# A change to a kernel

A Trainium2 kernel in raw Bass. Each change is traced through the code before it is run; then its result is given, and at the end why.

## The inputs

From the reference program:

~~~python
kernel_name = 'mk_gnn_resnorm_d4_gnn_r8_260f5a'
~~~

The reference program's inputs, by name, type and shape:

~~~text
x: float32 [1250, 512]
src: int32 [21250]
dst: int32 [21250]
edge_attr_4: float32 [21250, 4]
edge_attr_8: float32 [21250, 8]
L0_gnn_W_gat: float32 [512, 512]
L0_gnn_att_src: float32 [8, 64]
L0_gnn_att_dst: float32 [8, 64]
L0_gnn_gat_bias: float32 [512]
L0_gnn_bn_gamma: float32 [512]
L0_gnn_bn_beta: float32 [512]
L0_gnn_W_skip: float32 [512, 512]
L0_gnn_b_skip: float32 [512]
L1_gnn_W_up0: float32 [128, 128]
L1_gnn_W_up1: float32 [128, 128]
L1_gnn_W_mlp1: float32 [8, 64]
L1_gnn_W_mlp2: float32 [64, 64]
L1_gnn_W_mlp3: float32 [64, 64]
L1_gnn_W_mlp4: float32 [64, 512]
L1_gnn_W_out0: float32 [256, 128]
L1_gnn_W_out1: float32 [256, 128]
L2_gnn_W: float32 [512, 512]
L2_gnn_a: float32 [1024, 1]
L2_gnn_base_w: float32 [512, 512]
L2_gnn_spline_w: float32 [512, 512, 8]
L3_gnn_w: float32 [512, 1024]
~~~

## The kernel

This version passes the check below. Parts that the changes do not touch are left out, as marked.

~~~python
import numpy as np
import concourse.bass as bass
from concourse import mybir
from contextlib import ExitStack
N, D, E = 1250, 512, 21250
H, C = 8, 64
MUL, HID = 128, 64
NP, NB = 125, 10
KT = D // 128
EC = E // NP
GT = 4
GS = GT * 128
G = (E + NB * (GS - 1)) // GS
# ... lines 14 to 22 left out
NSPL = 8
# ... lines 24 to 35 left out
NBK = 2 * NB
NPAIR = NT // 2
WP = 4
SKIP0 = 3
NQ = 4
NDG = G // 2
# ... lines 42 to 47 stand in the diff
assert NP * NB == N and NP * EC == E and ROUNDS * SB == EC and ROUNDS % 2 == 1
class Chain:
    def __init__(self, eng, sem):
        self.eng, self.sem, self.n, self.i, self.per, self.at = eng, sem, 0, None, 0, 0
    def link(self, ins):
        ins.then_inc(self.sem, 1)
        self.at += 1
        if self.i is None:
            self.n, self.at = self.n + self.at, 0
            self.eng.wait_ge(self.sem, self.n)
        else:
            self.eng.wait_ge(self.sem, self.i * self.per + (self.n + self.at))
# ... lines 60 to 64 left out
        self.i, self.per, self.at = i, per, 0
    def leave(self, times):
        assert self.at == self.per, (self.at, self.per)
        self.n += times * self.per
        self.i, self.at = None, 0
def build(nc, a, out):
    f32, i32, u32 = mybir.dt.float32, mybir.dt.int32, mybir.dt.uint32
    f32r = mybir.dt.float32r
    i16 = mybir.dt.int16
    bf16, f16, u16 = mybir.dt.bfloat16, mybir.dt.float16, mybir.dt.uint16
    ALU = mybir.AluOpType
    ACT = mybir.ActivationFunctionType
    X = mybir.AxisListType.X
    ctx = ExitStack()
    with ctx:
        def sb(name, shape, dt=f32):
            return ctx.enter_context(nc.sbuf_tensor(name, shape, dt))
        def dram(name, shape, dt=f32):
            return nc.dram_tensor(name, shape, dt, kind="Internal").ap()
        def sem(name):
            return ctx.enter_context(nc.semaphore(name))
        recs = dram("recs", (128 * NT, RW))
        as_rows = dram("as_rows", (2 * H, N))
        uv_rows = dram("uv_rows", (2 * H, N))
        den_rows = dram("den_rows", (H, N))
# ... lines 90 to 96 stand in the diff
        cnt_s = sb("cnt_s", [NP, NB, N], u16)
        gld = sb("gld", [128, 2, TP * RW])
        gpk = sb("gpk", [1, 2, G // 2], i32)
# ... lines 100 to 108 left out
        upper = sb("upper", [128, 128])
        ones = sb("ones", [128, 192])
        iota_src = sb("iota_src", [128, N], f16)
        iota_dst = sb("iota_dst", [128, NP], f32)
# ... lines 113 to 123 stand in the diff
            words = size if dt in (f32, f32r, i32, u32) else (size + 1) // 2
            assert off + words <= ARENA
            v = arena[:shape[0], off:off + words]
            if dt != f32:
                v = v.bitcast(dt)
            if len(shape) == 3:
                v = v.rearrange("p (a b) -> p a b", a=shape[1])
            if len(shape) == 4:
                v = v.rearrange("p (a b c) -> p a b c", a=shape[1], b=shape[2])
            return v
        PS = ctx.enter_context(nc.psum_tensor("PS", [128, 8, 512], f32))
# ... lines 135 to 141 left out
        pos = nxt([NP, EC], u32)
# ... lines 143 to 145 left out
        tot, base = nxt([NP, NBK]), nxt([NP, NBK])
# ... lines 147 to 149 left out
        assert o[0] <= 12000
        b_rows = at(12000, [128, D])
        xT = at(13000, [128, KT, N])
        w_gat, w_skip = at(18000, [128, KT, D]), at(20048, [128, KT, D])
        att_d = at(22096, [128, KT, 2 * H])
        wgT = at(26000, [128, KT, D])
        h_sb = at(23120, [NP, NB, D])
        wa = sb("wa", [128, KT, 32])
        rows4 = cnt_s[:, 2:4, :].rearrange("p a n -> p (a n)").bitcast(f32)
        blk_i, dl_i = at(12520, [NP, EC], i32), at(12790, [NP, EC], i32)
        blk_e = at(12700, [NP, EC], f16)
        mask_e = cnt_s[:].rearrange("p b n -> p (b n)")[:, 0:NDB * EC].rearrange("p (b e) -> p b e", b=NDB)
        cum_e = cnt_d[:, 0:NDB * EC].bitcast(f16).rearrange("p (b e) -> p b e", b=NDB)
        val_e = at(1020, [NP, NDB, EC], u16)
        mask_k, cum_k, val_k = at(1020, [NP, NBK, EC], u16), at(2720, [NP, NBK, EC], f16), at(4420, [NP, NBK, EC], u16)
# ... lines 165 to 214 left out
        ring = at(10240, [128, 2 * GT, D])
        xT1 = at(14336, [128, KT, N])
        xup_st = at(19500, [NP, 2, D])
# ... lines 218 to 225 left out
        gidx = sb("gidx", [128, 2, TP], u32)
# ... lines 227 to 229 left out
        t2, e2 = at(15000, [NP, 2, HB * NP]), at(23000, [NP, 2, HB * NP])
        wa2 = sb("wa2", [128, KT, 32])
        rows4b = at(0, [128, N])
        w_l2, w2T = at(26976, [128, KT, D]), at(20600, [128, KT, D])
# ... lines 234 to 242 left out
        w_sp = at(12500, [128, 2, KT * D])
        basis_at = [at(o, [128, KT * HB * NP]) for o in (27000, 5000)]
        silu_at = (basis_at[0], at(7500, [128, KT * HB * NP]))
# ... lines 246 to 256 stand in the diff
        s_asb_free = sem("s_asb_free")
        s_asb_in0 = sem("s_asb_in0")
        s_asb_in1 = sem("s_asb_in1")
# ... lines 260 to 281 left out
        s_fin_ok = sem("s_fin_ok")
# ... lines 283 to 318 left out
        s_p3_ok = sem("s_p3_ok")
# ... lines 320 to 373 left out
        s_wl2_in = sem("s_wl2_in")
# ... lines 375 to 381 left out
        s_xt_cp = sem("s_xt_cp")
        s_xt_ps = sem("s_xt_ps")
# ... lines 384 to 387 left out
        s_y1_cp = sem("s_y1_cp")
        s_y1_ps = sem("s_y1_ps")
        s_y2_cp = sem("s_y2_cp")
# ... lines 391 to 396 stand in the diff
        block = ctx.enter_context(nc.Block())
        NCH = -(-NDG // DGB) * 4
        def width(blk):
# ... lines 400 to 432 left out
        def bass_row(v, p):
            return v.rearrange("(a n) -> a n", a=1).to_broadcast([p, v.shape[0]])
        @block.sync
        def _(sp):
# ... lines 437 to 440 left out
            sp.dma_start(x_sb[:, HB:, :], a["x"].rearrange("(b p) n -> p b n", p=NP)[:, HB:, :]).then_inc(s_x_in1, 16)
# ... lines 442 to 465 left out
            def load_row(h):
                sp.dma_start(as_b[:, h % 2, :], as_rows[h:h + 1, :].to_broadcast([NP, N])).then_inc(s_asb_in0, 16)
# ... lines 468 to 480 left out
            for q in range(2):
                sp.dma_start(UV[:, 1, q, :], uv_rows[1 + q * H:2 + q * H, :].to_broadcast([NP, N])).then_inc(s_uv_in1, 16)
            with sp.Fori(0, H // 2 - 1) as i:
                for par in range(2):
                    sp.wait_ge(s_uv_free, i * 2 + (par + 3))
                    for q in range(2):
                        sp.dma_start(UV[:, par, q, :], uv_rows[bass.ds(i * 2 + (par + 2 + q * H), 1), :].to_broadcast([NP, N]))\
# ... lines 488 to 495 left out
            sp.dma_start(w_l2, kview(a["L2_gnn_W"])).then_inc(s_wl2_in, 16)
            sp.dma_start(a2r[:], a["L2_gnn_a"].rearrange("(r p) k -> r (p k)", p=128)).then_inc(s_wl2_in, 16)
            def load_h3(pair, par):
                sp.dma_start(h3[:, par, :], h3_rows[bass.ds(pair, 1), :, :].rearrange("q p n -> (q p) n"))\
                  .then_inc(s_h3_in0 if par == 0 else s_h3_in1, 16)
            def load_recs(pair, par):
                sp.dma_start(gld[:, par, :], recs.rearrange("(p i t) k -> i p (t k)", i=NDG, t=TP)
                             [bass.ds(pair, 1), :, :].rearrange("i p k -> (i p) k"))\
# ... lines 504 to 510 left out
            with sp.Fori(0, G // 4 - 1) as i:
# ... lines 512 to 518 left out
            def spline_weights(q, slot):
                sp.dma_start(w_sp[:, slot, :].rearrange("p (k n) -> p k n", k=KT),
                             spl[bass.ds(q, 1), :, :, :].rearrange("q p k n -> (q p) k n"))\
                  .then_inc(s_wsp_in0 if slot == 0 else s_wsp_in1, 16)
            spline_weights(0, 1)
# ... lines 524 to 529 stand in the diff
                    spline_weights(i * 2 + (par + 2), 1 - par)
            with sp.Fori(0, NSPL // 2) as i:
                for par in range(2):
                    sp.wait_ge(s_sp_free, i * 2 + (NSPL + par + 1))
                    spline_weights(i * 2 + par, 1 - par)
            wl3 = a["w_l3T"].rearrange("(q k p) n -> q p k n", p=128, q=2)
            sp.wait_ge(s_silu_ok, 3)
            sp.wait_ge(s_sv_ok, 2 * NSPL)
            sp.dma_start(w_near, wl3[1]).then_inc(s_wl2_in, 16)
# ... lines 539 to 544 stand in the diff
            sp.wait_ge(s_out_done, 16 * NB)
        @block.gpsimd
        def _(pool):
            pool.memset(upper[:], 1.0)
            pool.memset(ident[:], 0.0)
            pool.memset(ones[:], 1.0)
# ... lines 551 to 558 left out
            for r in range(4):
                pool.memset(w64[:, r:r + 1], float(64 ** r))
            for r in range(WP):
                pool.memset(w32[:, r:r + 1], float(32 ** r))
            pool.memset(gidx[:], 0).then_inc(s_const0, 1)
            pool.iota(iota_src[:], pattern=[[1, N]], base=0, channel_multiplier=0, allow_small_or_imprecise_dtypes=True)
            pool.iota(iota_dst[:], pattern=[[1, NP]], base=0, channel_multiplier=0, allow_small_or_imprecise_dtypes=True)
# ... lines 566 to 571 stand in the diff
            pool.affine_select(out=ident[:], in_=ident[:], compare_op=ALU.not_equal, fill=1.0, base=0,
                               pattern=[[-1, 128]], channel_multiplier=1).then_inc(s_consts, 1)
            pool.wait_ge(s_recs_clear, 16 * NQ)
            pool.wait_ge(s_rec_ok, 1)
            for c in range(EC):
                j, sent = c // SB, s_scattered0 if (c // SB) % 2 == 0 else s_scattered1
                if c % SB == 0 and j >= 2:
                    pool.wait_ge(sent, 16 * SB * (j // 2))
                    pool.nop(nofuse=True)
                pool.indirect_dma_start(out=recs, out_offset=bass.IndirectOffsetOnAxis(pos[:, c:c + 1], 0),
                                        in_=rec[:, c, :], in_offset=None).then_inc(sent, 16)
            for h in range(HROWS + 2, H):
                pool.wait_ge(s_asb_free, h + 1)
                pool.nop(nofuse=True)
                pool.dma_start(as_b[:, h % 2, :], as_rows[h:h + 1, :].to_broadcast([NP, N]))\
# ... lines 587 to 589 left out
            with pool.Fori(0, H // 2 - 1) as i:
                pool.wait_ge(s_head_free, i * 2 + 4)
                pool.nop(nofuse=True)
                for q in range(2):
                    pool.dma_start(den_rows[bass.ds(i * 2 + q, 1), :], drow[q * C:q * C + 1, :]).then_inc(s_den_io, 16)
                pool.wait_ge(s_den_io, i * 96 + 32)
                pool.nop(nofuse=True)
                pool.dma_start(dcol[:], den_rows[bass.ds(i * 2, 2), :].rearrange("h (p j) -> p h j", p=NP)).then_inc(s_den_io, 16)
                pool.wait_ge(s_rrow_ok, i + 1)
                pool.nop(nofuse=True)
                pool.dma_start(rec_rows[bass.ds(i * 2, 2), :].rearrange("h (p j) -> p h j", p=NP), rcol[:]).then_inc(s_den_io, 16)
                pool.wait_ge(s_den_io, i * 96 + 64)
                pool.wait_ge(s_norm_ok, i + 1)
                pool.nop(nofuse=True)
                for q in range(2):
                    pool.dma_start(rrow[q * C:(q + 1) * C, :], rec_rows[bass.ds(i * 2 + q, 1), :].to_broadcast([C, N]))\
                        .then_inc(s_den_io, 16)
            pool.wait_ge(s_head_free, H + 1)
            pool.nop(nofuse=True)
            pool.dma_start(den_rows[H - 2:H - 1, :], drow[0:1, :]).then_inc(s_den_io, 16)
            pool.wait_ge(s_den_io, DEN_IO + 16)
            pool.nop(nofuse=True)
            pool.dma_start(dcol[:, 0, :], den_rows[H - 2:H - 1, :].rearrange("h (p j) -> p (h j)", p=NP)).then_inc(s_den_io, 16)
            pool.wait_ge(s_rrow_ok, H // 2)
            pool.nop(nofuse=True)
# ... lines 615 to 617 left out
            pool.nop(nofuse=True)
            pool.dma_start(rrow[0:C, :], rec_rows[H - 2:H - 1, :].to_broadcast([C, N])).then_inc(s_den_io, 16)
            pool.wait_ge(s_pv_done, WR + H * NB)
            pool.memset(acc, 0.0).then_inc(s_acc_zero, 1)
            with pool.Fori(0, G // 4) as i:
                for par in range(2):
                    pool.wait_ge(s_gld_in0 if par == 0 else s_gld_in1, i * 16 + 16)
                    pool.nop(nofuse=True)
                    g3 = gld[:, par, :]
                    pool.wait_ge(s_sel_ok, i * (2 * TP) + (TP * par + TP))
                    pool.nop(nofuse=True)
                    pool.tensor_copy(gidx[:, par, :], g3.bitcast(u32).rearrange("p (t k) -> p t k", k=RW)[:, :, R_SRCI])
# ... lines 630 to 634 left out
                    pool.nop(nofuse=True)
                    for m in range(TP):
                        if m % 2 == 0:
                            pool.wait_ge(s_prod_ok, i * (2 * TP) + (TP * par + m + 2))
                            pool.nop(nofuse=True)
                        pool.indirect_dma_start(out=ring[:, m, :], out_offset=None, in_=xup,
# ... lines 641 to 648 stand in the diff
            def uv_transposes(src, nr, done, b0):
                for b in range(NB):
                    ins = t.transpose(PS[:nr, b0 + b // 4, (b % 4) * NP:(b % 4 + 1) * NP], src[:, b, 0:nr], ident[:NP, :NP])
# ... lines 652 to 654 left out
            t.matmul(PS[:NP, 1, 0:NDB], upper[:NP, :NP], tot_e[:], start=True, stop=True)
            t.matmul(PS[:, 1, 64:64 + NDB], ones[:NP, 0:128], tot_e[:], start=True, stop=True).then_inc(s_order_ps, 1)
            def count_order():
                pe.wait_ge(s_tot_ok, 2)
                t.matmul(PS[:NP, 0, 0:NBK], upper[:NP, :NP], tot, start=True, stop=True)
                t.matmul(PS[:, 0, 32:32 + NBK], ones[:NP, 0:128], tot, start=True, stop=True).then_inc(s_order_ps, 1)
# ... lines 661 to 669 left out
            def x_block(b):
                if b % HB == 0:
# ... lines 672 to 723 left out
            t.matmul(PS[:NBK, 3, 8:9], gbase[0:1, :], ones[0:1, 0:1], start=True, stop=True).then_inc(s_gc_ps, 1)
# ... lines 725 to 935 left out
            for b in range(NB + 3):
                if b == 5:
                    pe.wait_ge(s_wl2_in, 32)
# ... lines 939 to 1056 left out
            for hf in range(2):
                pe.wait_ge(s_uv2_in, 6 + 4 * (hf + 1))
                for k in range(NB):
                    pe.wait_ge(s_p2_ok, hf * NB + k + 1)
                    for f in range(2):
                        ins = agg_part(x_feat(k, f), 4 * hf + 2 * f, k, hf * HB * NP, (hf + 1) * HB * NP)
                        if k == NB - 1:
                            ins.then_inc(s_l2_agg, 1)
            def column_sums():
                pe.wait_ge(s_l2_cp, 4)
                pe.wait_ge(s_psum_ok, NB - 1)
                for q in range(3):
                    n0, n1 = q * 512, min(N, (q + 1) * 512)
                    ins = t.matmul(PS[:, 5 + q, 0:n1 - n0], ones[:NP, 0:128], Psum[:, n0:n1], start=True, stop=True)
# ... lines 1071 to 1081 left out
            def spline_product(half, b, k, lhs, w, first):
                return t.matmul(PS[:NP, y2_bank(half, b), :], lhs[:, (k * HB + b) * NP:(k * HB + b + 1) * NP],
                                w[:, k * D:(k + 1) * D], start=(first and k == 0), stop=False, skip_group_check=True)
            def spline_step(half, i, par):
                slot = 1 - par
                pe.wait_ge(s_wsp_in0 if slot == 0 else s_wsp_in1, i * 16 + 16 * (4 * half + 1))
                pe.wait_ge(s_basis_ok, i * 2 + (NSPL * half + par + 1))
                for b in range(HB):
# ... lines 1090 to 1092 left out
            pe.wait_ge(s_wl2_in, 48)
            pe.wait_ge(s_silu_ok, 1)
            for k in range(KT):
                if k == KT - 1:
                    pe.wait_ge(s_silu_ok, 2)
                for b in range(HB):
                    ins = spline_product(0, b, k, silu_at[0], base_w, True)
            ins.then_inc(s_sp_free, 1)
            with pe.Fori(0, NSPL // 2) as i:
                for par in range(2):
                    spline_step(0, i, par)
            pe.wait_ge(s_silu_ok, 3)
            for b in range(HB):
                if b == 3:
# ... lines 1107 to 1115 stand in the diff
                    pe.wait_ge(s_xt_cp, 3 * NB + b - 1)
                for k in range(KT):
                    ins = t.transpose(PS[:, 1 + b % 2, k * 128:k * 128 + NP], x_sb[:, b, k * 128:(k + 1) * 128], ident[:NP, :NP])
# ... lines 1119 to 1151 stand in the diff
            act.dma_start(x_sb[:, 0:HB, :], a["x"].rearrange("(b p) n -> p b n", p=NP)[:, 0:HB, :]).then_inc(s_x_in, 16)
            act.dma_start(w_gat, kview(a["L0_gnn_W_gat"])).then_inc(s_w0_in, 16)
            def ln_sqrt(layer, b):
                act.wait_ge(s_ln_var, (layer - 1) * NB + b + 1)
                A(rstd[:, b:b + 1], mv[:, b, 1:2], ACT.Sqrt, bias=epsc[:NP, :]).then_inc(s_ln_sd, 1)
            def evac_T(dst, done, copied, banks, n0, layer, then):
                if layer:
                    ln_sqrt(layer, 0)
                for b in range(NB):
                    if layer and b + 1 < NB:
                        ln_sqrt(layer, b + 1)
                    act.wait_ge(done, n0 + b + 1)
                    A(dst[:, :, b * NP:(b + 1) * NP],
                      PS[:, banks[b % 2], :].rearrange("p (k n) -> p k n", k=KT)[:, :, 0:NP], ACT.Copy).then_inc(copied, 1)
# ... lines 1166 to 1169 left out
            def evac_uv(dst, nr, b0, ok, done):
                act.wait_ge(done, 1)
                for q in range(3):
                    n0, n1 = q * 4 * NP, min(N, (q + 1) * 4 * NP)
                    ins = A(dst[:, n0:n1], PS[:nr, b0 + q, 0:n1 - n0], ACT.Copy)
                ins.then_inc(ok, 1)
            def scale_lanes(j):
# ... lines 1177 to 1179 left out
                for n in range(SB):
                    r, e, c = (j % SBUFS) * PR + n // 2, n % 2, j * SB + n
                    ins = A(lane_dl[:, r, :, e], lane_oh[:, r, :, e], ACT.Copy, scale=dl1[:, c:c + 1])
                ins.then_inc(s_lane_cp, 1)
            def gat_out(b):
                act.wait_ge(s_h_ps, b + 1)
                A(h_sb[:, b, :], PS[:NP, 6 + b % 2, :], ACT.Copy).then_inc(s_h_cp, 1)
            def w_transposed(c):
                act.wait_ge(s_wt_ps, c + 1)
                A(wgT[:, c, :], PS[:, 2 + c % 2, :], ACT.Copy).then_inc(s_wa_cp, 1)
            for b in range(NB):
                act.wait_ge(s_xt_ps, b + 1)
                A(xT[:, :, b * NP:(b + 1) * NP],
                  PS[:, 4 + b % 2, :].rearrange("p (k n) -> p k n", k=KT)[:, :, 0:NP], ACT.Copy).then_inc(s_xt_cp, 1)
            for b in range(HB):
# ... lines 1195 to 1199 left out
            A(wa[:, :, 0:2 * H], PS[:, 2, 0:KT * 2 * H].rearrange("p (k n) -> p k n", k=KT), ACT.Copy).then_inc(s_wa_cp, 1)
            for b in range(HB, NB - 2):
                gat_out(b)
            def quad_out(q, bank):
                n0, n1 = q * 512, min(N, (q + 1) * 512)
                act.wait_ge(s_r4_ps, q + 1)
                A(rows4[:, n0:n1], PS[:NP, bank, 0:n1 - n0], ACT.Copy).then_inc(s_r4_cp, 1)
            def rows_out(q):
                n0, n1 = q * 512, min(N, (q + 1) * 512)
                act.wait_ge(s_rows_ps, q + 1)
                A(rows16[:, n0:n1], PS[:2 * H, 2 + q % 2, 0:n1 - n0], ACT.Copy).then_inc(s_rows_cp, 1)
# ... lines 1211 to 1224 left out
            def counts_out(n):
# ... lines 1226 to 1229 left out
                A(cnt_ev[:, n % 3, :], psv, ACT.Copy).then_inc(s_cnt_left, 1)
            def skip_out(b):
                act.wait_ge(s_skip_ps, b + 1)
                A(x_sb[:, b, :], PS[:NP, 6 + b % 2, :], ACT.Copy).then_inc(s_skip_cp, 1)
            for n in range(NPAIR):
                counts_out(n)
                if n == 1:
                    act.wait_ge(s_cols_ps, 1)
                    A(sc[:].rearrange("p b n -> p (b n)"), PS[:NP, 6, 0:NB * 2 * H], ACT.Copy).then_inc(s_cols_cp, 1)
# ... lines 1239 to 1241 left out
            def cast_counts(b):
                if b >= 2:
                    act.wait_ge(s_cntt_ps, 3 * (b - 1))
                A(cnt_f[:, b % 2, :], cd[:, b, :], ACT.Copy).then_inc(s_cntf_ok, 1)
            act.wait_ge(s_cnt_flushed, NPAIR)
            cast_counts(0)
            for b in range(NB):
                if b + 1 < NB:
                    cast_counts(b + 1)
                for q in range(3):
                    u, j0, j1 = 3 * b + q, 4 * q, min(NB, 4 * q + 4)
                    act.wait_ge(s_cntt_ps, u + 1)
                    A(cnt_s[:, j0:j1, b * NP:(b + 1) * NP],
                      PS[:NP, 6 + u % 2, 0:(j1 - j0) * NP].rearrange("p (j n) -> p j n", n=NP), ACT.Copy).then_inc(s_cnts_cp, 1)
# ... lines 1256 to 1262 left out
            def feat_in(blk):
# ... lines 1264 to 1267 left out
                A(fT[:, blk % 2, 0:w], PS[:, 0, 0:w], ACT.Copy).then_inc(s_ft_cp, 1)
# ... lines 1269 to 1297 left out
            def rows_in(dst, n):
                for q in range(2):
                    for c in range(3):
                        n0, n1 = c * 4 * NP, min(N, (c + 1) * 4 * NP)
                        act.wait_ge(s_uvt2_ps, n + 3 * q + c + 1)
                        A(dst[:, q, n0:n1], PS[:NP, 3 * q + c, 0:n1 - n0], ACT.Copy).then_inc(s_uv2_in, 1)
# ... lines 1304 to 1358 left out
            def xup_out(b):
# ... lines 1360 to 1362 left out
                A(xup_st[:, b % 2, :], PS[:NP, 2 + b % 2, :], ACT.Copy, scale=float(MUL) ** -0.5).then_inc(s_xup_cp, 1)
                if b == 3:
                    act.wait_ge(s_wt_ps, KT + 2)
                    A(a2[:].rearrange("p q t -> p (q t)"), PS[:, 1, 0:2 * KT], ACT.Copy).then_inc(s_wa_cp, 1)
                if 4 <= b < 4 + KT:
                    act.wait_ge(s_wt_ps, KT + (b - 4) + 3)
                    A(w2T[:, b - 4, :], PS[:, b % 2, :], ACT.Copy).then_inc(s_wa_cp, 1)
            evac_T(xT1, s_xt_ps, s_xt_cp, (4, 5), NB, 1, xup_out)
            act.wait_ge(s_wt_ps, 2 * KT + 3)
            A(wa2[:, :, 0:2], PS[:, 5, 0:KT * 2].rearrange("p (k n) -> p k n", k=KT), ACT.Copy).then_inc(s_wa_cp, 1)
            act.wait_ge(s_w1_in, 16 * 6)
            A(w_o0[:, 1, :], w_o0[:, 1, :], ACT.Copy, scale=3.0 ** -0.5).then_inc(s_wo_ok, 1)
# ... lines 1375 to 1387 left out
            def x2_in(b):
                act.wait_ge(s_xt_ps, 2 * NB + b + 1)
                A(xT2[:, :, b * NP:(b + 1) * NP],
                  PS[:, 6 + b % 2, :].rearrange("p (k n) -> p k n", k=KT)[:, :, 0:NP], ACT.Copy).then_inc(s_xt_cp, 1)
            m5 = msgT.rearrange("p (h j) (b n) -> p h j b n", h=2, n=DB)
            def msg_in(b):
                for h in range(2):
                    act.wait_ge(s_mt_ps, 2 * b + h + 1)
                    A(m5[:, h, :, 4 * b:4 * b + 4, :].rearrange("p j b n -> p b j n"),
                      PS[:, 2 * (b % 2) + h, :].rearrange("p (b j n) -> p b j n", b=4, n=DB), ACT.Copy).then_inc(s_mt_cp, 1)
# ... lines 1398 to 1406 left out
            for q in range(3):
                n0, n1 = q * 512, min(N, (q + 1) * 512)
                act.wait_ge(s_r4_ps, 4 + q)
                A(rows4b[:, n0:n1], PS[:, q, 0:n1 - n0], ACT.Copy).then_inc(s_r4_cp, 1)
            for q in range(3):
                n0, n1 = q * 512, min(N, (q + 1) * 512)
                act.wait_ge(s_st_ps, q + 1)
                A(st_b[:, n0:n1], PS[:NP, 3 + q, 0:n1 - n0], ACT.Copy).then_inc(s_st_ok, 1)
            act.wait_ge(s_cols_ps, 2)
            A(sc[:, :, 0:2], PS[:NP, 6, 0:NB * 2].rearrange("p (b n) -> p b n", n=2), ACT.Copy).then_inc(s_cols_cp, 1)
            HW = HB * NP
            def half_rows(hf):
                for q in range(2):
                    for c in range(2):
                        n0, n1 = hf * HW + c * 4 * NP, hf * HW + min(HB, 4 * (c + 1)) * NP
                        act.wait_ge(s_uvt2_ps, 6 + 4 * hf + 2 * q + c + 1)
                        A(UV2[:, q, n0:n1], PS[:NP, 4 * hf + 2 * q + c, 0:n1 - n0], ACT.Copy).then_inc(s_uv2_in, 1)
# ... lines 1424 to 1431 left out
            for hf in range(2):
                for f in range(2):
                    b0 = 4 * hf + 2 * f
                    act.wait_ge(s_l2_agg, 2 * hf + f + 1)
                    A(aggT[:, f, hf * HW:(hf + 1) * HW], PS[:, b0:b0 + 2, :].rearrange("p a n -> p (a n)")[:, 0:HW], ACT.Copy)\
                        .then_inc(s_l2_cp, 1)
            act.wait_ge(s_l2_agg, 6)
            A(aggT[:, 2, :], PS[:, 0:3, :].rearrange("p a n -> p (a n)")[:, 0:N], ACT.Copy).then_inc(s_l2_cp, 1)
            def as3(v):
                return v.rearrange("p (k n) -> p k n", k=KT)
            for half in range(2):
# ... lines 1443 to 1451 left out
                with act.Fori(0, NSPL // 2) as i:
                    for par in range(2):
                        act.wait_ge(s_cslot_ok, i * 2 + (8 * half + par + 1))
                        A(as3(sv), av, ACT.Abs, scale=KAPPA / STEP, bias=cslot[:, par:par + 1]).then_inc(s_sv_ok, 1)
                        act.wait_ge(s_sa_ok, i * 4 + (16 * half + 2 * par + 1))
                        A(sa2, sa, ACT.Square).then_inc(s_sq2_ok, 1)
                        act.wait_ge(s_sa_ok, i * 4 + (16 * half + 2 * par + 2))
# ... lines 1459 to 1465 stand in the diff
                  PS[:, 1 + b % 2, :].rearrange("p (k n) -> p k n", k=KT)[:, :, 0:NP], ACT.Copy).then_inc(s_xt_cp, 1)
            for b in range(HB):
# ... lines 1468 to 1478 stand in the diff
        def _(dve):
            v = nc.vector
            ch = Chain(dve, s_dve_chain)
# ... lines 1482 to 1488 left out
            link(v.tensor_scalar(dl_i, dsti, DB - 1, None, ALU.bitwise_and))
            link(v.tensor_copy(blk_e, blk_i))
            for b in range(NDB):
                ins = v.tensor_scalar(mask_e[:, b, :], blk_e, float(b), None, ALU.is_equal)
# ... lines 1493 to 1496 left out
            v.tensor_tensor(tot_e[:, 1:NDB], cum_e[:, 1:NDB, EC - 1], cum_e[:, 0:NDB - 1, EC - 1], ALU.subtract).then_inc(s_tot_ok, 1)
# ... lines 1498 to 1509 left out
            link(v.tensor_tensor_scan(gend_e[:], ones[:, :NDB], ngf_e[:], 0.0, ALU.mult, ALU.add))
            link(v.tensor_tensor(gbase_e[:], gend_e[:], ngf_e[:], ALU.subtract))
            link(v.tensor_scalar(ngf_e[:], gbase_e[:], 128.0, -1.0, ALU.mult, ALU.add))
            link(v.tensor_tensor(ngf_e[:NP, 1:NDB], ngf_e[:NP, 1:NDB], cum_e[:, 0:NDB - 1, EC - 1], ALU.subtract))
            v.tensor_tensor(base_e[:], PS[:NP, 1, 0:NDB], ngf_e[:NP], ALU.add).then_inc(s_order_cp, 1)
            dve.wait_ge(s_order_cp, 1)
            link(v.tensor_copy(pair_e[:], base_e[:].unsqueeze(2).to_broadcast([NP, NDB, 2])))
# ... lines 1517 to 1519 left out
            link(v.tensor_tensor(as_pairs(val_s), as_pairs(cum_e), pair_e[:].unsqueeze(2).to_broadcast([NP, NDB, EC // 2, 2]),
# ... lines 1521 to 1548 left out
            v.tensor_tensor(tot[:, 1:NBK], cum_k[:, 1:NBK, EC - 1], cum_k[:, 0:NBK - 1, EC - 1], ALU.subtract).then_inc(s_tot_ok, 1)
# ... lines 1550 to 1557 left out
            v.tensor_tensor(base, PS[:NP, 0, 0:NBK], ngf[:NP], ALU.add).then_inc(s_order_cp, 1)
# ... lines 1559 to 1575 left out
            for j in range(ROUNDS):
# ... lines 1577 to 1584 left out
                v.tensor_tensor(lane_oh[:, rs], numbers(128), of_pairs(lane_f, 128), ALU.is_equal).then_inc(s_lane_ok, 1)
# ... lines 1586 to 1607 left out
            v.tensor_scalar(gblk[:], PS[0:1, 7, G:G + NPAIR // WP], -float(1 + 32 + 32 ** 2 + 32 ** 3), None, ALU.add).then_inc(s_gc_cp, 1)
# ... lines 1609 to 1613 left out
            def dst_onehots(w):
                if w >= 2:
                    dve.wait_ge(s_cnt_ps, WP * (w - 1))
                v.tensor_tensor(oh_dst[:, w % 2 * WP:(w % 2 + 1) * WP],
                                iota2[:, 0:2 * NP].rearrange("p (c t) -> p c t", t=2).unsqueeze(1).to_broadcast([128, WP, NP, 2]),
                                srt_d[:, 2 * WP * w:2 * WP * (w + 1)].rearrange("p (a t) -> p a t", t=2).unsqueeze(2)
                                .to_broadcast([128, WP, NP, 2]), ALU.is_equal).then_inc(s_oha_ok, 1)
# ... lines 1621 to 1784 left out
            def layernorm(layer, add, had=0):
                n0 = (layer - 1) * NB
                for b in range(NB + 1):
# ... lines 1788 to 1790 left out
                    if b >= 1:
                        dve.wait_ge(s_ln_sd, n0 + b)
                        link(v.reciprocal(rstd[:, b - 1:b], rstd[:, b - 1:b]))
                        v.tensor_scalar(x_sb[:, b - 1, :], x_sb[:, b - 1, :], mv[:, b - 1, 0:1], rstd[:, b - 1:b],
                                        ALU.subtract, ALU.mult).then_inc(s_x_ok, 1)
# ... lines 1796 to 1812 left out
            def products(m, par, n, n_pair, n_gath):
# ... lines 1814 to 1816 left out
                if m % 4 == 0:
                    dve.wait_ge(s_sel_ok, n + (2 * TP - 4))
                    dl = gslot[:, par, :].rearrange("p (t k) -> p t k", k=RW)[:, m:m + 4, R_DL:R_DL + 1]
                    v.tensor_tensor(eq4[:, m // 4, :].rearrange("p (t n) -> p t n", t=4),
                                    iota_dst[:, 0:DB].unsqueeze(1).to_broadcast([128, 4, DB]),
                                    dl.to_broadcast([128, 4, DB]), ALU.is_equal).then_inc(s_eq_ok, 1)
# ... lines 1823 to 1828 left out
                v.tensor_tensor(pr[:, :, 1:4, :], w[:, 1:4:2, :].unsqueeze(2).to_broadcast([128, 2, 3, MUL]),
                                xg[:, 1:4, :].unsqueeze(1).to_broadcast([128, 2, 3, MUL]), ALU.mult).then_inc(s_prod_ok, 1)
# ... lines 1831 to 1893 left out
            for u in range(2 * NB + 1):
# ... lines 1895 to 1899 left out
                if u >= 1:
                    k, cols = (u - 1) % NB, slice((u - 1) // NB * HW, ((u - 1) // NB + 1) * HW)
# ... lines 1902 to 1905 left out
            link(v.tensor_reduce(deg[:], cd, X, ALU.add))
# ... lines 1907 to 1916 left out
            for half in range(2):
                cols = slice(half * HB * NP, (half + 1) * HB * NP)
# ... lines 1919 to 1921 left out
            def basis_step(half, i, par):
                slot = 1 - par
                v.tensor_copy(cslot[:, par:par + 1], cen[:, bass.ds(i * 2 + par, 1)]).then_inc(s_cslot_ok, 1)
                dve.wait_ge(s_sv_ok, i * 2 + (8 * half + par + 1))
                v.tensor_scalar(sa, sv, 2 * KAPPA, 2 * KAPPA, ALU.min, ALU.subtract).then_inc(s_sa_ok, 1)
                v.tensor_scalar(sbb, sv, KAPPA, KAPPA, ALU.min, ALU.subtract).then_inc(s_sa_ok, 1)
# ... lines 1928 to 1932 left out
                v.scalar_tensor_tensor(basis_at[slot], sb2, 4.0, sa2, ALU.mult, ALU.subtract).then_inc(s_basis_ok, 1)
            def add3(b):
                v.tensor_tensor(x_sb[:, b, :], x_sb[:, b, :], PS[:NP, y2_bank(b // HB, b % HB), :], ALU.add).then_inc(s_y2_cp, 1)
            def scale3(b):
                dve.wait_ge(s_ln_sd, 2 * NB + b + 1)
                link(v.reciprocal(rstd[:, b:b + 1], rstd[:, b:b + 1]))
                v.tensor_scalar(x_sb[:, b, :], x_sb[:, b, :], mv[:, b, 0:1], rstd[:, b:b + 1],
                                ALU.subtract, ALU.mult).then_inc(s_x_ok, 1)
            with dve.Fori(0, NSPL // 2) as i:
                ch.enter(i, 4)
                for par in range(2):
                    basis_step(0, i, par)
            ch.leave(NSPL // 2)
# ... lines 1946 to 1951 stand in the diff
                            add3(b)
            dve.wait_ge(s_y2_cp, HB)
            for b in range(HB + 1):
                if b < HB:
# ... lines 1956 to 1961 stand in the diff
                    add3(b)
                    dve.wait_ge(s_y2_cp, b + 1)
                    ln_stats(b)
# ... lines 1965 to 1977 stand in the diff
            layernorm(4, add4)
_INS = ("x", "src", "dst", "edge_attr_4", "edge_attr_8", "L0_gnn_W_gat", "L0_gnn_att_src", "L0_gnn_att_dst",
        "L0_gnn_gat_bias", "L0_gnn_bn_gamma", "L0_gnn_bn_beta", "L0_gnn_W_skip", "L0_gnn_b_skip",
        "L1_gnn_W_up0", "L1_gnn_W_up1", "L1_gnn_W_mlp1", "L1_gnn_W_mlp2", "L1_gnn_W_mlp3", "L1_gnn_W_mlp4",
        "L1_gnn_W_out0", "L1_gnn_W_out1", "L2_gnn_W", "L2_gnn_a")
def kernel(**inputs):
# ... lines 1984 to 2000 left out
    out = nc.dram_tensor("out", (N, D), _mybir.dt.float32, kind="ExternalOutput").ap()
# ... lines 2002 to 2004 left out
~~~

## The check

Each version is built for the chip and then run in the instruction-level simulator with its race detector on. The run must end, and the outputs must be finite and agree with the reference within bounds. A version can fail by a data race, a semaphore race, a deadlock, NaN or inf, wrong values, a read of memory that it has not written, or a refusal by the build. The simulator fills memory that was never written with NaN and refuses most reads of bytes that still belong to an earlier tile. The race detector takes semaphore waits and drains, with what follows from them, as order. Queue order serves between TensorE's matmuls and transposes, except in the row-tile case below; on another engine it does not order a compute instruction's write after an earlier compute instruction's read, whatever the distance. It also counts as data races, when nothing orders them, two engines on one PSUM bank and 32-partition quadrant, reads included; two matmuls from different row tiles of one tiling mode into one bank and quadrant; and two Pool instructions in which different Q7 cores both read or both write the same 16 partitions, the cores being counted from each operand's start partition. A wait on an engine's compute instruction covers its earlier compute instructions. Most reads of SBUF or PSUM bytes last written under another tensor's name are refused, padding included.

## Change 1, to the kernel above

~~~diff
--- before.py
+++ after.py
@@ -42,6 +42,11 @@
 DGB = 4
 NSM = 17
 AHEAD = 3
+EXACT = 4096
+MAXBIG = 8
+ZB = (0, 3, 4, 5, 6, 7)
+SB4 = (1, 2, 6, 7)
+assert E // (EXACT + 1) <= MAXBIG
 assert NB % WR == 0 and G % 4 == 0
 HB = NB // 2
 assert E + NDB * 127 <= NT * 128 and G % 4 == 0
@@ -90,7 +95,10 @@
         rec_rows = dram("rec_rows", (H, N))
         h3_rows = dram("h3_rows", (G // 2, 128, GS))
         xup = dram("xup", (N, D))
+        cnt_rows = dram("cnt_rows", (N, N), u16)
+        z_rows = dram("z_rows", (2 * N, D))
         x_sb = sb("x_sb", [NP, NB, D])
+        cnt_at = -(-nc.sbuf_base // 32) * 32
         cnt_all = sb("cnt_d", [128, NB * SPAN], u16)
         cnt_d = cnt_all[:NP, :]
         base_w = cnt_all[:, 0:2 * KT * D].bitcast(f32)
@@ -113,11 +121,18 @@
         gblk = sb("gblk", [1, NPAIR // WP], i32)
         w32, gcol_k = sb("w32", [NBK, WP]), sb("gcol_k", [NBK, 1])
         epsc = sb("epsc", [128, 1])
+        outdeg, big, keep = (sb(name, [NP, NB]) for name in ("outdeg", "big", "keep"))
+        btot, bend, bslot = (sb(name, [NP, NB]) for name in ("btot", "bend", "bslot"))
+        bsel, bnode = sb("bsel", [NP, NB, MAXBIG]), sb("bnode", [NP, NB, MAXBIG])
+        blist, bred = sb("blist", [NP, 2, 128]), sb("bred", [NP, 2, MAXBIG])
+        node_no = sb("node_no", [NP, NB])
+        bidx_c, bidx_z, bvalid = sb("bidx_c", [128, 1], u32), sb("bidx_z", [128, 1], u32), sb("bvalid", [128, 1])
         mv = sb("mv", [NP, NB, 2])
         bst = sb("bst", [NP, NB, 6])
         rstd = sb("rstd", [NP, NB])
         deg = sb("deg", [NP, NB])
         ARENA = 29550
+        arena_at = -(-nc.sbuf_base // 32) * 32
         arena = sb("arena", [128, ARENA])
         def at(off, shape, dt=f32):
             size = int(np.prod(shape[1:]))
@@ -246,11 +261,17 @@
         sv, sa, sbb, sa2, sb2 = (at(o, [128, KT * HB * NP]) for o in (10000, 0, 2500, 21600, 24100))
         cen = sb("cen", [128, NSPL])
         cslot = sb("cslot", [128, 2])
-        w_near, w_self = at(16600, [128, KT, D]), at(0, [128, KT, D])
-        cnt50 = at(4100, [NP, NB, N])
-        z_sb = at(18700, [NP, NB, D])
-        fin = at(2100, [NP, 2, D])
-        xT3 = at(24000, [128, KT, N])
+        w_self = at(0, [128, KT, D])
+        w_near = at(16848, [128, KT, D])
+        cnt50 = nc.alloc_sbuf_tensor_at("cnt50", [128, NB, N], f32r, offset=arena_at + 4 * 4328)
+        z_hi = nc.alloc_sbuf_tensor_at("z_hi", [128, NB, D], f32r, offset=arena_at + 4 * 18896)
+        z_lo = nc.alloc_sbuf_tensor_at("z_lo", [128, NB, D], f32r, offset=cnt_at)
+        big_z = nc.alloc_sbuf_tensor_at("big_z", [128, D], f32r, offset=cnt_at + 4 * NB * D)
+        big_cnt = nc.alloc_sbuf_tensor_at("big_cnt", [128, N], f32r, offset=arena_at + 4 * 3072)
+        big_row = cnt_all[:, 2 * (NB + 1) * D:2 * (NB + 1) * D + N]
+        big_zrow = at(29020, [128, D])
+        fin = at(2048, [NP, 2, D])
+        xT3 = at(24016, [128, KT, N])
         s_acc_done = sem("s_acc_done")
         s_acc_zero = sem("s_acc_zero")
         s_aggT_ok = sem("s_aggT_ok")
@@ -391,6 +412,11 @@
         s_y3_cp = sem("s_y3_cp")
         s_y3_ps = sem("s_y3_ps")
         s_z_cp = sem("s_z_cp")
+        s_zlo_ok = sem("s_zlo_ok")
+        s_big_ok = sem("s_big_ok")
+        s_big_ps = sem("s_big_ps")
+        s_cntrow_io = sem("s_cntrow_io")
+        s_zrow_io = sem("s_zrow_io")
         s_z_ps = sem("s_z_ps")
         s_gath = [sem(f"s_gath{k}") for k in range(2 * GT)]
         s_h3_out = [s_h3_out0, s_h3_out1, s_h3_out2, s_h3_out3]
@@ -524,6 +550,7 @@
             sp.wait_ge(s_psum_ok, NB)
             sp.dma_start(base_w.rearrange("p (k n) -> p k n", k=KT), kview(a["base_wT"])).then_inc(s_wl2_in, 16)
             spline_weights(1, 0)
+            sp.dma_start(cnt_rows.rearrange("(b p) n -> p b n", p=NP), cnt_s[:]).then_inc(s_cntrow_io, 16)
             with sp.Fori(0, NSPL // 2 - 1) as i:
                 for par in range(2):
                     sp.wait_ge(s_sp_free, i * 2 + (par + 3))
@@ -539,6 +566,11 @@
             sp.wait_ge(s_basis_ok, 2 * NSPL)
             sp.wait_ge(s_wl2_in, 64)
             sp.dma_start(w_self, wl3[0]).then_inc(s_wl2_in, 16)
+            for b in range(NB):
+                sp.wait_ge(s_z_cp, b + 1)
+                sp.dma_start(z_rows[b * NP:(b + 1) * NP, :], z_hi[:NP, b, :].bitcast(f32)).then_inc(s_zrow_io, 16)
+                sp.wait_ge(s_zlo_ok, b + 1)
+                sp.dma_start(z_rows[N + b * NP:N + (b + 1) * NP, :], z_lo[:NP, b, :].bitcast(f32)).then_inc(s_zrow_io, 16)
             for b in range(NB):
                 sp.wait_ge(s_x_ok, 3 * NB + b + 1)
                 sp.dma_start(out[b * NP:(b + 1) * NP, :], x_sb[:, b, :]).then_inc(s_out_done, 16)
@@ -566,6 +598,7 @@
             pool.iota(iota2[:].rearrange("p (c t) -> p c t", t=2), pattern=[[1, NT], [0, 2]], base=0, channel_multiplier=0,
                       allow_small_or_imprecise_dtypes=True)
             pool.iota(cen[:], pattern=[[1, NSPL]], base=0, channel_multiplier=0, allow_small_or_imprecise_dtypes=True)
+            pool.iota(node_no[:], pattern=[[NP, NB]], base=0, channel_multiplier=1, allow_small_or_imprecise_dtypes=True)
             pool.wait_ge(s_const0, 1)
             pool.affine_select(out=upper[:], in_=upper[:], compare_op=ALU.is_gt, fill=0.0, base=0,
                                pattern=[[1, 128]], channel_multiplier=-1)
@@ -641,8 +674,18 @@
                                                 in_offset=bass.IndirectOffsetOnAxis(gidx[:, par, m:m + 1], 0))\
                             .then_inc(s_gath[m], 16)
             pool.wait_ge(s_sp_free, 2 + 2 * NSPL)
+            pool.wait_ge(s_big_ok, 1)
             for k in range(NB):
-                pool.tensor_copy(cnt50[:, k, :], cnt_s[:, k, :]).then_inc(s_p3_ok, 1)
+                pool.tensor_scalar(cnt50[:NP, k, :], cnt_s[:, k, :], keep[:, k:k + 1], None, ALU.mult).then_inc(s_p3_ok, 1)
+            pool.wait_ge(s_big_ok, 3)
+            pool.wait_ge(s_cntrow_io, 16)
+            pool.nop(nofuse=True)
+            pool.indirect_dma_start(out=big_row, out_offset=None, in_=cnt_rows,
+                                    in_offset=bass.IndirectOffsetOnAxis(bidx_c[:, 0:1], 0)).then_inc(s_cntrow_io, 16)
+            pool.wait_ge(s_zrow_io, 16 * 2 * NB)
+            pool.nop(nofuse=True)
+            pool.indirect_dma_start(out=big_zrow, out_offset=None, in_=z_rows,
+                                    in_offset=bass.IndirectOffsetOnAxis(bidx_z[:, 0:1], 0)).then_inc(s_zrow_io, 16)
         @block.tensor
         def _(pe):
             t = nc.tensor
@@ -1107,9 +1150,13 @@
                     pe.wait_ge(s_y2_cp, 2)
                 for k in range(KT):
                     spline_product(1, b, k, silu_at[1], base_w, True)
-            with pe.Fori(0, NSPL // 2) as i:
+            for i in range(NSPL // 2):
                 for par in range(2):
                     spline_step(1, i, par)
+                    if 2 * i + par == NSPL - 2:
+                        pe.wait_ge(s_big_ok, 1)
+                        t.matmul(PS[:NP, 0, 0:NB], upper[:NP, :NP], big[:], start=True, stop=True)
+                        t.matmul(PS[:NP, 0, 16:16 + NB], ones[:NP, 0:NP], big[:], start=True, stop=True).then_inc(s_big_ps, 1)
             def x3_transposes(b):
                 pe.wait_ge(s_x_ok, 2 * NB + b + 1)
                 if b >= 2:
@@ -1119,33 +1166,54 @@
                 ins.then_inc(s_xt_ps, 1)
             x3_transposes(0)
             x3_transposes(1)
+            pe.wait_ge(s_big_ok, 2)
+            for q in range(2):
+                ins = t.matmul(PS[:, 2, 125 + q:126 + q], blist[:, q, :], ones[:NP, 0:1],
+                               start=True, stop=True)
+            ins.then_inc(s_big_ps, 1)
             for c in range(NB):
                 pe.wait_ge(s_xt_cp, 3 * NB + c + 1)
                 if c == 0:
                     pe.wait_ge(s_wl2_in, 64)
-                if c == 1:
-                    pe.wait_ge(s_y2_cp, HB + 1)
-                if c >= 2:
-                    pe.wait_ge(s_z_cp, c - 1)
+                if 1 <= c < len(ZB):
+                    pe.wait_ge(s_y2_cp, HB + c)
+                if c >= len(ZB):
+                    pe.wait_ge(s_zlo_ok, c - len(ZB) + 1)
                 for k in range(KT):
-                    ins = t.matmul(PS[:NP, 3 * (c % 2), :], xT3[:, k, c * NP:(c + 1) * NP], w_near[:, k, :],
+                    ins = t.matmul(PS[:NP, ZB[c % len(ZB)], :], xT3[:, k, c * NP:(c + 1) * NP], w_near[:, k, :],
                                    start=(k == 0), stop=(k == KT - 1))
                 ins.then_inc(s_z_ps, 1)
+                if c == 1:
+                    pe.wait_ge(s_big_ok, 3)
                 if c + 2 < NB:
                     x3_transposes(c + 2)
-            pe.wait_ge(s_z_cp, NB)
-            pe.wait_ge(s_wl2_in, 80)
-            for b in range(NB):
+            def self_part(b):
+                if b >= len(SB4):
+                    pe.wait_ge(s_y3_cp, b - len(SB4) + 1)
+                for k in range(KT):
+                    t.matmul(PS[:NP, SB4[b % len(SB4)], :], xT3[:, k, b * NP:(b + 1) * NP], w_self[:, k, :],
+                             start=(k == 0), stop=(k == KT - 1))
+            def near_part(b):
                 if b >= 2:
                     pe.wait_ge(s_y3_cp, b - 1)
-                for k in range(KT):
-                    t.matmul(PS[:NP, 4 + b % 2, :], xT3[:, k, b * NP:(b + 1) * NP], w_self[:, k, :], start=(k == 0), stop=(k == KT - 1))
                 for k in range(NB):
                     if b == 0:
                         pe.wait_ge(s_p3_ok, k + 1)
-                    ins = t.matmul(PS[:NP, b % 2, :], cnt50[:, k, b * NP:(b + 1) * NP], z_sb[:, k, :],
-                                   start=(k == 0), stop=(k == NB - 1))
-                ins.then_inc(s_y3_ps, 1)
+                    for z, first in ((z_hi, k == 0), (z_lo, False)):
+                        t.matmul(PS[:NP, 3 * (b % 2), :], cnt50[:NP, k, b * NP:(b + 1) * NP], z[:NP, k, :], start=first, stop=False)
+                if b == 0:
+                    pe.wait_ge(s_big_ok, 4)
+                    pe.wait_ge(s_z_cp, NB + 1)
+                t.matmul(PS[:NP, 3 * (b % 2), :], big_cnt[:, b * NP:(b + 1) * NP], big_z[:], start=False, stop=True).then_inc(s_y3_ps, 1)
+            pe.wait_ge(s_wl2_in, 80)
+            pe.wait_ge(s_zlo_ok, HB + 1)
+            for b in range(len(SB4) - 1):
+                self_part(b)
+            pe.wait_ge(s_zlo_ok, NB)
+            for b in range(NB):
+                near_part(b)
+                if b + len(SB4) - 1 < NB:
+                    self_part(b + len(SB4) - 1)
         @block.scalar
         def _(act):
             A = nc.scalar.activation
@@ -1459,7 +1527,7 @@
                         A(sb2, sbb, ACT.Square).then_inc(s_sq2_ok, 1)
             def z_out(b):
                 act.wait_ge(s_z_ps, b + 1)
-                A(z_sb[:, b, :], PS[:NP, 3 * (b % 2), :], ACT.Copy).then_inc(s_z_cp, 1)
+                A(z_hi[:NP, b, :], PS[:NP, ZB[b % len(ZB)], :], ACT.Copy).then_inc(s_z_cp, 1)
             def x3_in(b):
                 act.wait_ge(s_xt_ps, 3 * NB + b + 1)
                 A(xT3[:, :, b * NP:(b + 1) * NP],
@@ -1468,11 +1536,13 @@
                 ln_sqrt(3, b)
             for b in range(NB):
                 x3_in(b)
-                if b < HB:
-                    ln_sqrt(3, HB + b)
+                for c in ((HB,), (HB + 1, HB + 2), (HB + 3, HB + 4))[b] if b < 3 else ():
+                    ln_sqrt(3, c)
                 if b >= 1:
                     z_out(b - 1)
             z_out(NB - 1)
+            act.wait_ge(s_zrow_io, 16 * (2 * NB + 1))
+            A(big_z[:], big_zrow, ACT.Copy).then_inc(s_z_cp, 1)
             for b in range(NB):
                 ln_sqrt(4, b)
         @block.vector
@@ -1946,6 +2016,14 @@
             for i in range(NSPL // 2):
                 for par in range(2):
                     basis_step(1, i, par)
+                    n = 2 * i + par
+                    if 1 <= n <= HB:
+                        ks = slice(2 * (n - 1), 2 * n)
+                        ins = v.tensor_reduce(outdeg[:, ks], cnt_s[:, ks, :], X, ALU.add)
+                        if n == HB:
+                            link(ins)
+                            v.tensor_scalar(keep[:], outdeg[:], float(EXACT), None, ALU.is_le)
+                            v.tensor_scalar(big[:], outdeg[:], float(EXACT), None, ALU.is_gt).then_inc(s_big_ok, 1)
                     if i == 0 and par == 0:
                         dve.wait_ge(s_sp_free, NSPL + 2)
                         for b in range(HB):
@@ -1956,6 +2034,38 @@
                     ln_stats(b)
                 if b >= 1:
                     scale3(b - 1)
+            def list_big():
+                dve.wait_ge(s_big_ps, 1)
+                v.memset(blist[:], 0.0)
+                link(v.tensor_copy(btot[:], PS[:NP, 0, 16:16 + NB]))
+                link(v.tensor_tensor_scan(bend[:], ones[:NP, :NB], btot[:], 0.0, ALU.mult, ALU.add))
+                link(v.tensor_tensor(bslot[:], bend[:], btot[:], ALU.subtract))
+                link(v.tensor_tensor(bslot[:], bslot[:], PS[:NP, 0, 0:NB], ALU.add))
+                link(v.tensor_tensor(bsel[:], bslot[:].unsqueeze(2).to_broadcast([NP, NB, MAXBIG]),
+                                     iota_dst[:NP, 0:MAXBIG].unsqueeze(1).to_broadcast([NP, NB, MAXBIG]), ALU.is_equal))
+                link(v.tensor_tensor(bsel[:], bsel[:], big[:].unsqueeze(2).to_broadcast([NP, NB, MAXBIG]), ALU.mult))
+                link(v.tensor_tensor(bnode[:], bsel[:], node_no[:].unsqueeze(2).to_broadcast([NP, NB, MAXBIG]), ALU.mult))
+                v.tensor_reduce(bred[:, 0, :], bnode[:].rearrange("p k r -> p r k"), X, ALU.add)
+                link(v.tensor_reduce(bred[:, 1, :], bsel[:].rearrange("p k r -> p r k"), X, ALU.add))
+                v.tensor_copy(blist[:].rearrange("p q (g r) -> p q g r", g=4)[:, :, :, 0:MAXBIG],
+                              bred[:].unsqueeze(2).to_broadcast([NP, 2, 4, MAXBIG])).then_inc(s_big_ok, 1)
+            def index_big():
+                dve.wait_ge(s_big_ps, 2)
+                v.tensor_copy(bidx_c[:], PS[:, 2, 125:126])
+                for g in range(4):
+                    r = slice(32 * g, 32 * g + 32)
+                    v.tensor_scalar(bidx_z[r], PS[r, 2, 125:126], float(N * (g % 2)), None, ALU.add)
+                v.tensor_copy(bvalid[:], PS[:, 2, 126:127]).then_inc(s_big_ok, 1)
+            def rows_big():
+                dve.wait_ge(s_cntrow_io, 32)
+                dve.wait_ge(s_big_ok, 3)
+                v.tensor_scalar(big_row[0:64], big_row[0:64], 0x7F80, None, ALU.bitwise_and)
+                link(v.tensor_scalar(big_row[64:128], big_row[64:128], 0x7F, None, ALU.bitwise_and))
+                v.tensor_scalar(big_cnt[:], big_row, bvalid[:], None, ALU.mult).then_inc(s_big_ok, 1)
+            def z_low(b):
+                dve.wait_ge(s_z_cp, b + 1)
+                v.tensor_tensor(z_lo[:NP, b, :], PS[:NP, ZB[b % len(ZB)], :], z_hi[:NP, b, :], ALU.subtract).then_inc(s_zlo_ok, 1)
+            list_big()
             dve.wait_ge(s_sp_free, 2 * NSPL + 2)
             for b in range(HB, NB + 1):
                 if b < NB:
@@ -1965,13 +2075,18 @@
                 if b > HB:
                     scale3(b - 1)
             dve.wait_ge(s_x_ok, 3 * NB)
+            index_big()
             link(v.tensor_scalar(deg[:], deg[:], 1.0, None, ALU.max))
             link(v.reciprocal(deg[:], deg[:]))
+            for b in range(NB):
+                z_low(b)
+                if b == HB:
+                    rows_big()
             def add4(b):
                 dve.wait_ge(s_y3_ps, b + 1)
-                v.tensor_scalar(fin[:, b % 2, :], PS[:NP, b % 2, :], deg[:, b:b + 1], None, ALU.mult).then_inc(s_fin_ok, 1)
+                v.tensor_scalar(fin[:, b % 2, :], PS[:NP, 3 * (b % 2), :], deg[:, b:b + 1], None, ALU.mult).then_inc(s_fin_ok, 1)
                 dve.wait_ge(s_fin_ok, 2 * b + 1)
-                v.tensor_tensor(fin[:, b % 2, :], fin[:, b % 2, :], PS[:NP, 4 + b % 2, :], ALU.add).then_inc(s_fin_ok, 1)
+                v.tensor_tensor(fin[:, b % 2, :], fin[:, b % 2, :], PS[:NP, SB4[b % len(SB4)], :], ALU.add).then_inc(s_fin_ok, 1)
                 dve.wait_ge(s_fin_ok, 2 * b + 2)
                 v.scalar_tensor_tensor(x_sb[:, b, :], fin[:, b % 2, :], 0.0, x_sb[:, b, :], ALU.max, ALU.add).then_inc(s_y3_cp, 1)
                 dve.wait_ge(s_y3_cp, b + 1)
~~~

### Trace

1. Inventory, in diff order.
- Constants EXACT, MAXBIG, ZB=(0,3,4,5,6,7), SB4=(1,2,6,7).
- DRAM cnt_rows and z_rows; addresses cnt_at and arena_at; small SBUF tiles outdeg to bvalid.
- Arena relayout: w_self, w_near, cnt50, z_hi, z_lo, big_z, big_cnt, big_row, big_zrow, fin, xT3.
- Semaphores s_zlo_ok, s_big_ok, s_big_ps, s_cntrow_io, s_zrow_io.
- SP: cnt_s to cnt_rows, and z_hi/z_lo to z_rows.
- Pool: node_no iota, cnt50 scaled by keep, two indirect gathers.
- PE: half-1 spline loop unrolled with two bank 0 matmuls, blist matmuls into bank 2, z over six banks, self_part/near_part.
- ACT: z_out into z_hi, regrouped ln_sqrt, big_z.
- DVE: outdeg/keep/big, list_big, index_big, rows_big, z_low, add4 banks.

2. Arena words. w_self 0–2048, fin 2048–3072, big_cnt 3072–4322, cnt50 4328–16828, w_near 16848–18896, z_hi 18896–24016, xT3 24016–29016, big_zrow 29020–29532, against ARENA 29550. Nothing overlaps. At cnt_at, z_lo takes 20480 bytes, big_z the next 2048, and big_row starts at u16 column 11264 = byte 22528. big_row's end at column 12514 depends on SPAN, which is left out.

3. Names. cnt50, z_hi, z_lo, big_z and big_cnt are written under the names that read them, and near_part slices `[:NP]` where only NP rows are written. big_cnt and big_z are written on all 128 rows. big_row and big_zrow stay views of cnt_all and arena and are filled by the gathers before reading. No stale name is read here.

4. Can the bank 0 matmuls at step 14 of half 1 damage a sum? The waits before z products, `s_y2_cp, HB + c` for c=1..5 on banks 3..7, indicate half 1 in banks 3–7; y2_bank itself is left out. Half 0's add3 runs at DVE step n=0, and s_big_ok 1 comes at n=5, so a half-0 use of bank 0 is over. The second start=True clears bits, not the data at columns 0–9. DVE's list_big reads bank 0, and PE writes it for c=0 only after `pe.wait_ge(s_big_ok, 2)`. Ordered.

5. The list itself. keep and big come from the n=5 reduce through `link(ins)`. bslot is an exclusive scan plus the strict-upper prefix, so big nodes get slots 0..7. Four groups of 32 receive eight entries each. Groups 0 and 1 keep count bits 0x7F80, groups 2 and 3 keep 0x7F; groups alternate z_hi and z_lo by `N * (g % 2)`. Empty slots index row 0 and get bvalid 0. The arithmetic is consistent, and every partition start is a multiple of 32.

6. Bank 2 and the blist matmuls. PE issues `x3_transposes(0)` (bank 1) and `x3_transposes(1)` (bank 1+1%2 = 2); the latter raises s_xt_ps to 3*NB+2 = 32. PE then does `pe.wait_ge(s_big_ok, 2)` and writes `PS[:, 2, 125 + q:126 + q]` on all 128 partitions. The columns are the gap between transposed blocks (0–124 and 128–252), so no bytes clash. The reader of bank 2 is ACT's x3_in(1), which waits `s_xt_ps, 3 * NB + b + 1` = 32, then reads PS[:, 2]. Is that read ordered with the matmuls?

7. Order "read before matmul" would need PE to wait on s_xt_cp ≥ 3*NB+2 first. The waits between are only s_big_ok 2; the s_xt_cp waits (31 at c=0, 32 at c=1) come after the blist matmuls. Could s_big_ok 2 imply x3_in(1)? It is incremented at the end of list_big on DVE, whose wait is s_big_ps 1. ACT reaches x3_in(1) only after x3_in(0) and ln_sqrt(3, HB), and that waits for DVE statistics of block 5, which DVE makes after list_big. So s_big_ok 2 does not follow the read.

8. Order "matmul before read" would need x3_in(1) to follow s_big_ps 2. Its s_xt_ps value 32 is posted by transposes(1), issued before the matmuls, so it does not cover them. Its ln_sqrt(3, HB) needs add3(5) and ln_stats(5), which wait s_sp_free, raised before the matmuls. DVE waits s_big_ps 2 only in index_big, after `dve.wait_ge(s_x_ok, 3 * NB)`, later still. Neither direction has an edge. The Trainium skill's PSUM page says any two of the three engines on one bank and 32-partition quadrant collide even at disjoint columns; here TensorE writes and ScalarE reads bank 2 in all four quadrants.

9. Is index_big's read of bank 2 safe against the same ACT read? s_x_ok 30 needs ln_sqrt(3, 9), issued at b=2 after x3_in(2), hence after x3_in(1). PE's transposes(3) into bank 2 wait at c=1 for s_big_ok 3. Both are closed; only the matmul side is missing.

10. Deadlock at c=1? s_big_ok 3 needs x_ok 30, which needs x3_in(2), which needs transposes(2), issued at c=0 under s_xt_cp 31. z_out(0) needs s_z_ps 1 from c=0. The chain ends.

11. z and final banks. c=6..9 reuse banks 0,3,4,5 after s_zlo_ok 1..4. self_part(0..2) uses 1,2,6 after s_zlo_ok 6, so banks 6 and 7 (c=4,5) are read; banks 1 and 2 are read by c=9's s_xt_cp 40. near_part uses banks 0 and 3 after s_zlo_ok 10. self_part(4) waits s_y3_cp 1 before bank 1, and near_part(2) waits s_y3_cp 1 before bank 0. Each is closed.

12. DMA counts. s_cntrow_io goes 16 then 32, the second issued after the first wait. s_zrow_io reaches 320 from 20 stores, then 336 from the gather; only those totals are awaited. Clean.

13. Weighing: the one fault on printed lines is step 8, present on every schedule as a missing edge. Wrong values are not suggested, and the unseen SPAN and y2_bank are not counted. The forecast is a data race: PE's blist matmuls against ACT's x3_in(1) in PSUM bank 2.

Verdict before the run: it fails with a data race (chance of passing: 22 in 100).

### Result

The version failed with a data race.

~~~text
PsumBankConflict: PSUM bank conflict (core 0): Activation READ(PS) and the earlier PE WRITE(PS) both use PSUM bank 2, partitions 0-31, and nothing orders them: the earlier instruction is PE instruction #4324 and engine Activation is only synchronized with PE instructions through #4322.
Prior Instruction I-4481 :  PE Matmult out=[dt.float32@PS_set+1150:[[4096, 128], [1, 1]]] in=[dt.float32@ones_set:[[192, 125], [1, 1]], dt.float32@blist_set+128:[[256, 125], [1, 128]]] start_tensor_calc=True stop_tensor_calc=True tile_size=(128, 128) tile_position=(0, 0)  update:S[s_big_ps]++1
Current Instruction I-6399 : ACT Activation wait:S[s_xt_ps]>=32 out=[dt.float32@arena_set+24141:[[29550, 128], [1250, 4], [1, 125]]] in=[dt.float32@PS_set+1024:[[4096, 128], [128, 4], [1, 125]], 0, 1, 0] func=ActivationFunctionType.Copy  update:S[s_xt_cp]++1
~~~

## Trying a fix

Step 8 found this fault. The message's PE write at `PS_set+1150` is column 126 of bank 2, the `q` = 1 `blist` matmul; its ACT read is `x3_in(1)`, whose `s_xt_ps` wait of 32 covers only the transposes. Waiting for `s_xt_cp` before the matmuls supplies the edge.

~~~diff
--- before.py
+++ after.py
@@ -1168,4 +1168,5 @@
             x3_transposes(1)
             pe.wait_ge(s_big_ok, 2)
+            pe.wait_ge(s_xt_cp, 3 * NB + 2)
             for q in range(2):
                 ins = t.matmul(PS[:, 2, 125 + q:126 + q], blist[:, q, :], ones[:NP, 0:1],
~~~

`s_xt_cp` reaches 32 only when `x3_in(1)` has read bank 2, so both matmuls follow that read. No cycle appears: `x3_in(1)` needs the two transposes and `ln_sqrt(3, HB)`, whose statistics come after `list_big`, which needs only `s_big_ps` 1. `index_big` also follows the read through `s_big_ps` 2. The remaining risk is a later fault in the gathers or in aliases behind left-out lines; a pass is likelier. Chance of passing: 77 in 100.

The patched version stopped with an error in the simulator.

~~~text
RuntimeError: Attempt to update semaphore #243 s_cntrow_io in software dma but it must start at 0 and instead its value is 16
~~~

### A second try, on top of the first

The bank 2 conflict no longer shows; with that edge in place the run stops at a second fault that the first one hid. The message says that `s_cntrow_io` holds 16 when a software DMA first uses it, where 0 is required. SP's store of `cnt_s` is a hardware-queue DMA and adds that 16; Pool then gives the same semaphore to its `big_row` gather. Trace step 12 counted totals only. `s_zrow_io` repeats the slip: SP's 20 stores bring it to 320 before Pool's `big_zrow` gather. A repair can let one kind of queue own each semaphore. Issuing these stores from Pool does that, keeps every awaited total, and needs no new semaphore; number 243 is already close to the 256 on the core, of which some are reserved.

~~~diff
--- before.py
+++ after.py
@@ -551,5 +551,4 @@
             sp.dma_start(base_w.rearrange("p (k n) -> p k n", k=KT), kview(a["base_wT"])).then_inc(s_wl2_in, 16)
             spline_weights(1, 0)
-            sp.dma_start(cnt_rows.rearrange("(b p) n -> p b n", p=NP), cnt_s[:]).then_inc(s_cntrow_io, 16)
             with sp.Fori(0, NSPL // 2 - 1) as i:
                 for par in range(2):
@@ -567,9 +566,4 @@
             sp.wait_ge(s_wl2_in, 64)
             sp.dma_start(w_self, wl3[0]).then_inc(s_wl2_in, 16)
-            for b in range(NB):
-                sp.wait_ge(s_z_cp, b + 1)
-                sp.dma_start(z_rows[b * NP:(b + 1) * NP, :], z_hi[:NP, b, :].bitcast(f32)).then_inc(s_zrow_io, 16)
-                sp.wait_ge(s_zlo_ok, b + 1)
-                sp.dma_start(z_rows[N + b * NP:N + (b + 1) * NP, :], z_lo[:NP, b, :].bitcast(f32)).then_inc(s_zrow_io, 16)
             for b in range(NB):
                 sp.wait_ge(s_x_ok, 3 * NB + b + 1)
@@ -675,4 +669,6 @@
                             .then_inc(s_gath[m], 16)
             pool.wait_ge(s_sp_free, 2 + 2 * NSPL)
+            pool.nop(nofuse=True)
+            pool.dma_start(cnt_rows.rearrange("(b p) n -> p b n", p=NP), cnt_s[:]).then_inc(s_cntrow_io, 16)
             pool.wait_ge(s_big_ok, 1)
             for k in range(NB):
@@ -683,4 +679,11 @@
             pool.indirect_dma_start(out=big_row, out_offset=None, in_=cnt_rows,
                                     in_offset=bass.IndirectOffsetOnAxis(bidx_c[:, 0:1], 0)).then_inc(s_cntrow_io, 16)
+            for b in range(NB):
+                pool.wait_ge(s_z_cp, b + 1)
+                pool.nop(nofuse=True)
+                pool.dma_start(z_rows[b * NP:(b + 1) * NP, :], z_hi[:NP, b, :].bitcast(f32)).then_inc(s_zrow_io, 16)
+                pool.wait_ge(s_zlo_ok, b + 1)
+                pool.nop(nofuse=True)
+                pool.dma_start(z_rows[N + b * NP:N + (b + 1) * NP, :], z_lo[:NP, b, :].bitcast(f32)).then_inc(s_zrow_io, 16)
             pool.wait_ge(s_zrow_io, 16 * 2 * NB)
             pool.nop(nofuse=True)
~~~

Both semaphores now start at 0 on Pool's software queue, and the totals 16, 32, 320 and 336 are unchanged. Pool issues the count gather before it waits for any z block, so `rows_big` at `b == HB` can go on and no cycle forms. Pool already read `cnt_s` after the same `s_sp_free` wait. The risks are a software-queue limit on the larger `cnt_rows` store and faults after the first gather, which has not yet run. Chance of passing: 72 in 100.

The patched version passed the check.

The run confirms that bank 2 is ordered and that both gathers complete under the check; the patched version was not run on a chip. The patch cures both faults. PE now holds the `blist` matmuls until `x3_in(1)` has read, and the `cnt_s` store gives up its early place: SP issued it before the loop that loads the rest of half 0's spline weights, while Pool issues it only after `s_sp_free` has reached `2 + 2 * NSPL`. The moves of the `cnt_rows` and `z_rows` stores were not tested apart, and no message names `s_zrow_io`: that it would have stopped the run too is inferred from the same rule.

## Why change 1 failed

The Trainium skill's PSUM page and the check both count two engines on one bank and 32-partition quadrant, whatever the columns. Before the change bank 2 took only the transposes here: ACT's read waited for each of them, and from `b >= 2` PE waited for `s_xt_cp`.

The second rule is the simulator's, and the skill's DMA page also gives it, there for any DMA semaphore: a semaphore must be 0 when a software DMA first uses it. In the run it was applied when a software DMA first took a semaphore that a hardware-queue DMA had already raised. Where the semaphore of an old Pool DMA is printed, no printed SP line raises it; that of Pool's `as_b` load is left out. `s_cntrow_io` and `s_zrow_io` are new with the change, and so is their sharing.

A chip could be harmed by the first fault: the PSUM page reports PSUM_COLLISION and wrong reads when such accesses overlap in time. Whether they would overlap here was not run.

The trace in hindsight. The forecast was right about the first failure. Steps 6 to 8 decided it: the same bank, the same wait value and the same two instructions, with both directions tested.

Step 12's "Clean" is false: it added up the counts without asking which queue raised each semaphore first. Step 13's "the one fault on printed lines is step 8" falls with it, for the second fault also stood on printed lines.

Step 4 is false in "at step 14 of half 1": the code says `2 * i + par == NSPL - 2`, which is 6 with NSPL = 8. Its ordering conclusion does not depend on that number. Step 5's "Empty slots index row 0" holds for the count gather only: in groups 1 and 3 `float(N * (g % 2))` makes an empty slot's `bidx_z` equal to N, and `bvalid` 0 cancels it either way.

Step 4 also rested on `y2_bank`, and step 2 left the end of `big_row` open because SPAN is not printed. The patched version's pass shows no fault from either.

To carry over. When a small matmul is tucked into unused columns of a PSUM bank that another engine is about to read, check that the reader's wait covers that matmul or that the matmul waits for the read; a semaphore value posted by an earlier matmul does not cover it, and disjoint columns do not separate the accesses. When counting DMA increments, check also that each semaphore is still 0 when a software DMA first uses it; here a hardware-queue DMA had already raised it.
